# A change to a kernel

A Trainium2 kernel in raw Bass. Each change is traced through the code before it is run; then its result is given, and at the end why.

## The kernel

This version passes the check below. Parts that the changes do not touch are left out, as marked.

~~~python
from contextlib import ExitStack
import concourse.bass as bass
# ... lines 3 to 8 stand in the diff
EXPSET = "natural_log_exp_and_others"
def wait(eng, sem, value):
    if value > 0:
        eng.wait_ge(sem, value)
def group_norm_scale(vec, pe, act, nc, s, stats, nstat, tmp, psum, quad, eps, scale, bias):
    own, dev, mean_g, var_g = tmp[:, 0:2], tmp[:, 2:3], tmp[:, 3:4], tmp[:, 4:5]
    lg, half = tmp[:, 5:6], tmp[:, 6:7]
    v, p, a = s
    def vector_steps(v0, p0, a0):
        nc.vector.bn_aggr(own, stats.rearrange("p n s -> p (n s)")).then_inc(v, 1)
        vec.wait_ge(p, p0 + 1)
        nc.vector.tensor_copy(mean_g, psum[:, 0:1]).then_inc(v, 1)
        vec.wait_ge(v, v0 + 2)
        nc.vector.tensor_sub(dev, own[:, 0:1], mean_g).then_inc(v, 1)
        vec.wait_ge(v, v0 + 3)
        nc.vector.tensor_mul(dev, dev, dev).then_inc(v, 1)
# ... lines 25 to 27 left out
        nc.vector.tensor_scalar(var_g, psum[:, 1:2], eps, None, ALU.add).then_inc(v, 1)
        vec.wait_ge(a, a0 + 2)
        nc.vector.tensor_mul(lg, half, half).then_inc(v, 1)
        vec.wait_ge(v, v0 + 7)
        nc.vector.tensor_mul(lg, lg, var_g).then_inc(v, 1)
        vec.wait_ge(v, v0 + 8)
        nc.vector.tensor_scalar(lg, lg, -0.5, 1.5, ALU.mult, ALU.add).then_inc(v, 1)
        vec.wait_ge(v, v0 + 9)
        nc.vector.tensor_mul(scale, lg, half).then_inc(v, 1)
        vec.wait_ge(v, v0 + 10)
        nc.vector.tensor_scalar(bias, mean_g, scale, -1.0, ALU.mult, ALU.mult).then_inc(v, 1)
    def tensor_steps(v0, p0, a0):
        pe.wait_ge(v, v0 + 1)
        nc.tensor.matmul(psum[:, 0:1], quad, own[:, 0:1], start=True, stop=True).then_inc(p, 1)
        pe.wait_ge(v, v0 + 5)
        nc.tensor.matmul(psum[:, 1:2], quad, dev, start=True, stop=True).then_inc(p, 1)
    def scalar_steps(v0, p0, a0):
        act.wait_ge(v, v0 + 6)
        nc.scalar.activation(lg, var_g, ACT.Ln).then_inc(a, 1)
        act.wait_ge(a, a0 + 1)
        nc.scalar.activation(half, lg, ACT.Exp, scale=-0.5).then_inc(a, 1)
    return vector_steps, tensor_steps, scalar_steps
GN_V, GN_P, GN_A = 11, 2, 2
def build(nc, x, win, wout, xpw, dtw, cw, cols, alog, wqkv, wo2, temp, quad_d, pick_d, sel_d, selb_d,
          ident_d, out):
    B, C, H, W = x.shape
    T = H * W
    ROWS = 8
    N = ROWS * W
    CPB = H // ROWS
    NCH = B * CPB
    XT = C // P
    K = win.shape[0]
    NT = NCH * K
    R = dtw.shape[0]
    NS = 4
    PW = W + 2
    XTR = x.rearrange("b (p t) h w -> b p t (h w)", t=XT)
    OUTR = out.rearrange("b (p t) h w -> b p t (h w)", t=XT)
# ... lines 67 to 72 stand in the diff
        quad = sbk("quad", [P, P])
        gsc = sbk("gsc", [P, 2 * B])
        gbi = sbk("gbi", [P, 2 * B])
# ... lines 76 to 82 stand in the diff
        layer0(nc, shared)
        layer1(nc, shared)
def layer0(nc, g):
    (B, C, T, N, ROWS, W, CPB, NCH, XT, K, NT, R, NS, PW) = (
        g[n] for n in "B C T N ROWS W CPB NCH XT K NT R NS PW".split())
    XTR, x1_d, woc_d, bc_d = g["XTR"], g["x1_d"], g["woc_d"], g["bc_d"]
    quad, gsc, gbi, stats1, gtmp = g["quad"], g["gsc"], g["gbi"], g["stats1"], g["gtmp"]
    DI = K * P
    with ExitStack() as ctx:
        def sb(name, shape):
            return ctx.enter_context(nc.sbuf_tensor(name, shape, F32))
        cwt = sb("conv_w", [P, K, 9])
        colt = sb("cols", [P, 5, K])
        At = sb("A", [P, K * NS])
        xpt = sb("xproj_w", [P, K, R + 2 * NS])
        dtt = sb("dt_w", [64 + R, DI // 2])
# ... lines 99 to 102 left out
        with ExitStack() as c0:
            NXR = 4
            xs = c0.enter_context(nc.sbuf_tensor("xstage", [P, NXR, T], F32))
            stats0 = c0.enter_context(nc.sbuf_tensor("stats0", [P, B, CPB * XT, 6], F32))
            wst = c0.enter_context(nc.sbuf_tensor("wstage", [P, K, C], F32))
            wsg = c0.enter_context(nc.sbuf_tensor("wscaled", [P, K, C], F32))
            avg = c0.enter_context(nc.sbuf_tensor("avg", [P, P], F32))
            pm = c0.enter_context(nc.psum_tensor("pm", [P, 2, 512], F32))
            pb = c0.enter_context(nc.psum_tensor("pb", [P, 512], F32))
            pg = c0.enter_context(nc.psum_tensor("pg", [P, 512], F32))
            s_par = c0.enter_context(nc.semaphore("s_par"))
            s_wst = c0.enter_context(nc.semaphore("s_wst"))
            s_xs = [c0.enter_context(nc.semaphore(f"s_xs{n}")) for n in range(NXR)]
            s_st = c0.enter_context(nc.semaphore("s_st"))
            s_gv = c0.enter_context(nc.semaphore("s_gv"))
            s_gp = c0.enter_context(nc.semaphore("s_gp"))
            s_ga = c0.enter_context(nc.semaphore("s_ga"))
            s_set = c0.enter_context(nc.semaphore("s_set"))
            s_wsg = c0.enter_context(nc.semaphore("s_wsg"))
            s_cm = c0.enter_context(nc.semaphore("s_colmean"))
            s_bmp = c0.enter_context(nc.semaphore("s_bmp"))
            s_cen = c0.enter_context(nc.semaphore("s_cen"))
            s_wod = c0.enter_context(nc.semaphore("s_wod"))
            s_A = c0.enter_context(nc.semaphore("s_A"))
            H2 = C // 2
            params = [(cwt[:], g["cw"]), (colt[:], g["cols"]), (At[:], g["alog"]), (xpt[:], g["xpw"]),
                      (dtt[0:R, :], g["dtw"][:, 0:DI // 2]), (dtt[64:64 + R, :], g["dtw"][:, DI // 2:DI]),
                      (quad[:], g["quad_d"]), (pick[:], g["pick_d"])]
            NB = T // 512
            with nc.Block() as block:
                @block.sync
                def _(sp):
                    for dst, src in params:
                        sp.dma_start(dst, src).then_inc(s_par, 16)
                    for n in range(B * XT):
                        b, t = divmod(n, XT)
                        wait(sp, s_st, NB * (n - NXR + 1))
                        sp.dma_start(xs[:, n % NXR, :], XTR[b, :, t, :]).then_inc(s_xs[n % NXR], 16)
# ... lines 141 to 143 left out
                    for m in range(XT):
                        sp.dma_start(woc_d[m], wsg[:, :, m * P:(m + 1) * P]).then_inc(s_wod, 16)
                    sp.wait_ge(s_wod, 16 * XT)
                def steps(b):
                    return group_norm_scale(nc.vector, nc.tensor, nc.scalar, nc, (s_gv, s_gp, s_ga),
                                            stats0[:, b], NB * XT, gtmp, pg, quad[:], 1e-5,
                                            gsc[:, b:b + 1], gbi[:, b:b + 1])
                @block.vector
                def _(vec):
                    nc.vector.memset(avg[:], 1.0 / DI).then_inc(s_set, 1)
                    nc.vector.memset(ones32[:], 1.0).then_inc(s_set, 1)
                    for n in range(B * XT):
                        b, t = divmod(n, XT)
# ... lines 157 to 160 left out
                    vec.wait_ge(s_par, 16 * len(params))
                    vec.wait_ge(s_st, NB * B * XT)
                    for b in range(B):
                        v0, p0, a0 = b * GN_V, b * GN_P, b * GN_A
                        wait(vec, s_gv, v0)
                        steps(b)[0](v0, p0, a0)
# ... lines 167 to 173 left out
                    nc.vector.tensor_copy(bm[:], pb[:, 0:XT]).then_inc(s_set, 1)
                @block.scalar
                def _(act):
                    nc.scalar.preload_act_table_set(EXPSET)
                    act.wait_ge(s_par, 16 * len(params))
# ... lines 179 to 182 left out
                    for k in range(K):
                        nc.scalar.activation(wsg[:, k, :], wst[:, k, :], ACT.Copy,
                                             scale=lng[:, k:k + 1]).then_inc(s_wsg, 1)
# ... lines 186 to 188 left out
                def _(pe):
                    pe.wait_ge(s_set, 1)
                    pe.wait_ge(s_wsg, K)
                    for h in range(2):
                        for k in range(K):
                            last = nc.tensor.matmul(pm[:, h, 0:H2], avg[:], wsg[:, k, h * H2:(h + 1) * H2],
                                                    start=(k == 0), stop=(k == K - 1))
                        last.then_inc(s_cm, 1)
                    for m in range(XT):
                        for k in range(K):
                            last = nc.tensor.matmul(pb[:, m:m + 1], wst[:, k, m * P:(m + 1) * P],
                                                    lnb[:, k:k + 1], start=(k == 0), stop=(k == K - 1))
                    last.then_inc(s_bmp, 1)
                    for b in range(B):
                        steps(b)[1](b * GN_V, b * GN_P, b * GN_A)
        NW, NO, NV, NX, NG = 2, 2, 3, 2, 3
        NU = 3 * K + 4
        HALF = K // 2
        WR = sb("win_ring", [P, NW, XT, P])
        OR = sb("wout_ring", [P, NO, HALF, P])
# ... lines 209 to 213 left out
        XN = sb("xn", [P, XT, N + W])
# ... lines 215 to 229 left out
        def ps(name, shape):
            return ctx.enter_context(nc.psum_tensor(name, shape, F32))
# ... lines 232 to 235 left out
        def sem(name):
            return ctx.enter_context(nc.semaphore(name))
        s_win = [sem(f"s_win{n}") for n in range(NW)]
        s_wor = [sem(f"s_wor{n}") for n in range(NO)]
        s_xin, s_bw, s_b, s_c = sem("s_xin"), sem("s_bw"), [sem("s_b0"), sem("s_b1")], sem("s_c")
        s_xrl = [sem(f"s_xrl{n}") for n in range(NX)]
        s_xrs = [sem(f"s_xrs{n}") for n in range(NX)]
        (s_xn, s_inp, s_row, s_rowev, s_vev, s_hin, s_hout, s_tap0, s_tap, s_silu, s_xp, s_xd, s_dt,
# ... lines 244 to 246 left out
         s_zero, s_wp, s_wm, s_oa) = (sem("q_" + n) for n in (
# ... lines 248 to 280 left out
        def cols_of(c):
            k = c % CPB
            lo = 0 if k == 0 else (ROWS * k + 1) * W
            hi = T if k == CPB - 1 else (ROWS * (k + 1) + 1) * W
# ... lines 285 to 292 left out
        def load_x(eng, c):
            lo, hi = cols_of(c)
            wait(eng, s_inp, K * c)
            eng.dma_start(XN[:, :, 0:hi - lo], XTR[c // CPB, :, :, lo:hi]).then_inc(s_xin, 16)
        with nc.Block() as block:
# ... lines 298 to 354 left out
            def _(pe):
                def in_proj(i):
                    c, j = divmod(i, K)
                    lo, hi = cols_of(c)
# ... lines 359 to 363 left out
                    if c % CPB == 0:
                        off = W
                        for t in range(XT):
                            last = nc.tensor.matmul(p_in[:, 0:W], WR[:, i % NW, t, :], XN[:, t, 0:W],
# ... lines 368 to 371 left out
                    for t in range(XT):
                        last = nc.tensor.matmul(p_in[:, 0:n], WR[:, i % NW, t, :], XN[:, t, off:off + n],
                                                start=(t == 0), stop=(t == XT - 1))
                    last.then_inc(s_inp, 1)
                for S in range(SLOTS):
# ... lines 377 to 385 left out
                    if c is not None:
# ... lines 387 to 391 left out
                        for k in range(h * HALF, (h + 1) * HALF):
                            last = nc.tensor.matmul(p_op[:], OR[:, e % NO, k - h * HALF, :], ucol(c * K + k),
# ... lines 394 to 411 left out
                    for q in range(3):
# ... lines 413 to 417 left out
                        for k in range(4 * q, 4 * q + 4):
                            last = nc.tensor.matmul(p_ms[0:R + 2 * NS, :], xpt[:, k, :], ucol(c * K + k),
# ... lines 420 to 433 left out
            def _(act):
                nc.scalar.preload_act_table_set(EXPSET)
                act.wait_ge(s_pad, 1)
                def load_norm(c):
                    lo, hi = cols_of(c)
# ... lines 439 to 443 left out
                def decay(i, n):
# ... lines 445 to 447 left out
                    nc.scalar.activation(decays[e % NDA], RR[:, i % 2, :], ACT.Exp,
                                         scale=At[:, j * NS + n:j * NS + n + 1]).then_inc(s_da, 1)
# ... lines 450 to 468 left out
                for S in range(SLOTS):
# ... lines 470 to 513 left out
                    if c is not None:
                        act.wait_ge(s_mean, c + 1)
                        nc.scalar.activation(MS[:], p_ms[:], ACT.Square).then_inc(s_msq, 1)
# ... lines 517 to 521 left out
                    if i is not None:
# ... lines 523 to 528 left out
                        nc.scalar.activation(rows(p_cv[:]), win_view(i, 1, 1), ACT.Identity,
                                             bias=convb[:, j:j + 1], scale=cwt[:, j, 4:5]).then_inc(s_tap0, 1)
                    c = chunk_at(S, S_LN + 1)
                    if c is not None:
# ... lines 533 to 536 left out
                        nc.scalar.activation(RS[:], RS[:], ACT.Exp, scale=-0.5).then_inc(s_rs0, 1)
                    c = chunk_at(S, S_LN - 1)
                    if c is not None:
                        act.wait_ge(s_ln, K * (c + 1))
                        nc.scalar.activation(LS[:], p_ln[:], ACT.Copy).then_inc(s_ls, 1)
# ... lines 542 to 544 left out
            def _(pool):
# ... lines 546 to 548 left out
                for S in range(SLOTS):
                    i = tile(S, L_Y)
                    if i is not None:
                        gi = G[:, i % NG]
                        pool.wait_ge(s_cm, i + 1)
                        nc.gpsimd.tensor_tensor(gi[:, 0:2], gi[:, 0:2], gi[:, 2:4], ALU.add).then_inc(s_ns1, 1)
                    i = tile(S, L_CH)
                    if i is not None:
# ... lines 557 to 559 left out
                        nc.gpsimd.tensor_tensor(TM[:], EE[:], TM[:], ALU.subtract).then_inc(s_w1, 1)
                        nc.gpsimd.tensor_tensor(RR[:, h, :], RR[:, h, :], LL[:], ALU.add).then_inc(s_w3, 1)
                        pool.wait_ge(s_w1, i + 1)
                        pool.wait_ge(s_w3, i + 1)
                        nc.gpsimd.tensor_tensor(RR[:, h, :], RR[:, h, :], TM[:], ALU.add).then_inc(s_delta, 1)
                        pool.wait_ge(s_delta, i + 1)
                        wait(pool, s_dbu, i)
                        nc.gpsimd.tensor_tensor(DU[:], RR[:, h, :], ucol(i), ALU.mult).then_inc(s_du, 1)
# ... lines 568 to 570 left out
                        nc.gpsimd.tensor_tensor(G[:, i % NG], DU[:].unsqueeze(1).broadcast_to([P, NS, N]),
                                                BB[:, c % 2], ALU.mult).then_inc(s_dbu, 1)
# ... lines 573 to 579 left out
                    if c is not None:
                        pool.wait_ge(s_var, c + 1)
                        nc.gpsimd.tensor_scalar(MS[:], MS[:], 0.0, 1e-5, ALU.max, ALU.add).then_inc(s_vare, 1)
                        pool.wait_ge(s_rs0, c + 1)
                        for q, (o, a, b2) in enumerate(((LS, RS, RS), (LS, LS, MS), (LS, None, None), (RS, RS, LS))):
# ... lines 585 to 588 left out
                            else:
                                op = nc.gpsimd.tensor_tensor(o[:], a[:], b2[:], ALU.mult)
                            op.then_inc(s_nt if q < 3 else s_rstd, 1)
            @block.vector
            def _(vec):
                def scan(i, n):
                    c, j = divmod(i, K)
# ... lines 596 to 603 left out
                    nc.vector.tensor_tensor_scan(gn, decays[e % NDA], gn, init, ALU.mult, ALU.add)\
# ... lines 605 to 608 left out
                def times_c(i):
# ... lines 610 to 612 left out
                    nc.vector.tensor_tensor(gi, gi, CB[:], ALU.mult).then_inc(s_cm, 1)
                def tap(i, q):
                    dy, dx = TAPS[q]
                    c, j = divmod(i, K)
# ... lines 617 to 621 left out
                    if q == len(TAPS) - 1:
                        dst = ucol(i)
                        if i >= NU:
                            cf, jf = divmod(i - NU, K)
                            vec.wait_ge(s_op, 2 * XT * cf + 2 * XT - (1 if jf < HALF else 0))
                    nc.vector.scalar_tensor_tensor(rows(dst), win_view(i, dy, dx),
                                                   cwt[:, j, 3 * dy + dx:3 * dy + dx + 1],
                                                   rows(p_cv[:]), ALU.mult, ALU.add).then_inc(s_tap, 1)
                def skip_add(i):
                    vec.wait_ge(s_ns1, i + 1)
                    vec.wait_ge(s_du, i + 1)
                    nc.vector.scalar_tensor_tensor(ucol(i), ucol(i), Dp[:, i % K:i % K + 1], G[:, i % NG, 0, :],
                                                   ALU.mult, ALU.add).then_inc(s_ns2, 1)
                def last_add(i):
                    vec.wait_ge(s_ns2, i + 1)
                    nc.vector.tensor_tensor(ucol(i), ucol(i), G[:, i % NG, 1, :], ALU.add).then_inc(s_y, 1)
                def scale_out(r):
                    vec.wait_ge(s_op, 2 * r + 2)
                    vec.wait_ge(s_rstd, r // XT + 1)
                    nc.vector.tensor_tensor(p_op[:], p_op[:], RS[:], ALU.mult).then_inc(s_oa, 1)
                def residual_add(r):
# ... lines 643 to 645 left out
                    nc.vector.scalar_tensor_tensor(XR[:, r % NX, :], p_op[:], bm[:, m:m + 1], XR[:, r % NX, :],
                                                   ALU.add, ALU.add).then_inc(s_ov, 1)
                for S in range(SLOTS):
                    a, b, y, r = tile(S, L_SCAN), tile(S, L_CONV), tile(S, L_Y), out_at(S, S_OV)
                    c = chunk_at(S, S_LN + 1)
                    if c is not None:
                        vec.wait_ge(s_e2, c + 1)
                        nc.vector.tensor_tensor(MS[:], p_ms[:], MS[:], ALU.subtract).then_inc(s_var, 1)
# ... lines 654 to 663 left out
                        keep_state(a)
                    if b is not None:
                        tap(b, 4)
                    if b is not None:
                        for n in range(5, len(TAPS)):
                            tap(b, n)
                    if a is not None:
                        times_c(a)
                    if y is not None:
                        skip_add(y)
                        last_add(y)
                    r = out_at(S, S_OV + 1)
                    if r is not None:
                        c, m = divmod(r, XT)
                        bb, k = divmod(c, CPB)
                        vec.wait_ge(s_ov, r + 1)
# ... lines 680 to 700 stand in the diff
        small = sb("small", [P, 8, XT])
        tmpc = sb("tmpc", [P, XT])
        sel = sb("sel", [P, XT, NH])
        lsel = sb("lsel", [P, XT, NH])
        selb = sb("selb", [NH, C])
        ident = sb("ident", [P, P])
# ... lines 707 to 875 stand in the diff
                    nc.vector.tensor_scalar(small[:, 0, :], small[:, 0, :], 1e-24, None, ALU.max).then_inc(s_n2, 1)
                    vec.wait_ge(s_n2, 4 * b + 2)
                    nc.vector.reciprocal(small[:, 1, :], small[:, 0, :]).then_inc(s_n2, 1)
                    vec.wait_ge(s_n2, 4 * b + 3)
                    nc.vector.tensor_mul(small[:, 6, :], small[:, 1, :], tmpc[:]).then_inc(s_n2, 1)
                    vec.wait_ge(s_n2, 4 * b + 4)
# ... lines 882 to 921 stand in the diff
                    nc.vector.tensor_mul(small[:, 2, :], small[:, 2, :], small[:, 4, :]).then_inc(s_fin, 1)
                    vec.wait_ge(s_fin, f0 + 4)
                    nc.vector.tensor_scalar(small[:, 3, :], small[:, 2, :], -1.0, -1.0, ALU.mult, ALU.add)\
# ... lines 925 to 939 stand in the diff
    from concourse.bass_utils import run_bass_kernel_spmd
    a = {n.replace("L0_conv_", "").replace("L1_conv_", "l1_"): np.asarray(v) for n, v in inputs.items()}
    C, DI = 768, 1536
    XT, K = C // P, DI // P
    NH = a["l1_temp"].shape[0]
    def col(v):
        return v.reshape(K, P).T
    head = np.arange(C) // (C // NH)
    pick = np.zeros((P, 2, P), np.float32)
    pick[:64, 0] = pick[64:, 1] = 1.0 / (32 * DI)
    arrays = {
        "x": a["x"],
        "win": a["in_proj_w"].reshape(K, P, P, XT).transpose(0, 2, 3, 1),
        "wout": a["out_proj_w"].T.reshape(K, P, P, XT).transpose(1, 0, 3, 2).reshape(P, K, C),
        "xpw": a["x_proj_w"].T.reshape(K, P, -1).transpose(1, 0, 2),
        "dtw": a["dt_w"][0].T,
        "cw": a["conv_w"].reshape(K, P, 9).transpose(1, 0, 2),
        "cols": np.stack([col(a["conv_b"]), col(a["dt_b"][0]), col(a["D_param"][0]), col(a["ln_g"]),
                          col(a["ln_b"])], axis=1),
        "alog": a["A_log"][0].reshape(K, P, -1).transpose(1, 0, 2).reshape(P, -1),
        "wqkv": a["l1_W_qkv"].T.reshape(P, XT, C),
        "wo2": a["l1_W_out"].T.reshape(XT, P, P, XT).transpose(1, 0, 3, 2).reshape(P, XT, C),
        "temp": a["l1_temp"][head, 0].reshape(XT, P).T,
        "quad_d": np.kron(np.eye(P // 4), np.full((4, 4), 0.25)).astype(np.float32),
        "pick_d": pick,
        "sel_d": (head.reshape(XT, P).T[:, :, None] == np.arange(NH)).astype(np.float32),
        "selb_d": (np.arange(NH)[:, None] == head).astype(np.float32),
        "ident_d": np.eye(P, dtype=np.float32),
# ... lines 968 to 970 left out
    args = [nc.dram_tensor(n, v.shape, mybir.dt.from_np(v.dtype), kind="ExternalInput").ap()
            for n, v in arrays.items()]
    out = nc.dram_tensor("out", a["x"].shape, F32, kind="ExternalOutput").ap()
# ... lines 974 to 976 left out
~~~

## The check

Each version is built for the chip and then run in the instruction-level simulator with its race detector on. The run must end, and the outputs must be finite and agree with the reference within bounds. A version can fail by a data race, a semaphore race, a deadlock, NaN or inf, wrong values, a read of memory that it has not written, or a refusal by the build. The simulator fills memory that was never written with NaN and refuses most reads of bytes that still belong to an earlier tile. The race detector takes semaphore waits and drains, with what follows from them, as order. Queue order serves between TensorE's matmuls and transposes, except in the row-tile case below; on another engine it does not order a compute instruction's write after an earlier compute instruction's read, whatever the distance. It also counts as data races, when nothing orders them, two engines on one PSUM bank and 32-partition quadrant, reads included; two matmuls from different row tiles of one tiling mode into one bank and quadrant; and two Pool instructions in which different Q7 cores both read or both write the same 16 partitions, the cores being counted from each operand's start partition. A wait on an engine's compute instruction covers its earlier compute instructions. Most reads of SBUF or PSUM bytes last written under another tensor's name are refused, padding included.

## Change 1, to the kernel above

~~~diff
--- before.py
+++ after.py
@@ -3,6 +3,7 @@
 from concourse import mybir
 from concourse.alu_op_type import AluOpType as ALU
 F32 = mybir.dt.float32
+F32R = mybir.dt.float32r
 ACT = mybir.ActivationFunctionType
 AX = mybir.AxisListType
 P = 128
@@ -67,6 +68,7 @@
     x1_d = nc.dram_tensor("x1_scratch", [B, P, XT, T], F32).ap()
     woc_d = nc.dram_tensor("wout_scratch", [XT, P, K, P], F32).ap()
     bc_d = nc.dram_tensor("bc_scratch", [NCH, 2 * NS, N], F32).ap()
+    ws_d = nc.dram_tensor("wsplit_scratch", [2, XT, P, 2, C], F32).ap()
     with ExitStack() as keep:
         def sbk(name, shape):
             return keep.enter_context(nc.sbuf_tensor(name, shape, F32))
@@ -76,7 +78,7 @@
         stats1 = sbk("stats1", [P, B, CPB * XT, 6])
         gtmp = sbk("gtmp", [P, 8])
         shared = dict(B=B, C=C, T=T, N=N, ROWS=ROWS, W=W, CPB=CPB, NCH=NCH, XT=XT, K=K, NT=NT, R=R, NS=NS, PW=PW,
-                      XTR=XTR, OUTR=OUTR, x1_d=x1_d, woc_d=woc_d, bc_d=bc_d, quad=quad, gsc=gsc, gbi=gbi,
+                      XTR=XTR, OUTR=OUTR, x1_d=x1_d, woc_d=woc_d, bc_d=bc_d, ws_d=ws_d, quad=quad, gsc=gsc, gbi=gbi,
                       stats1=stats1, gtmp=gtmp, win=win, wout=wout, xpw=xpw, dtw=dtw, cw=cw, cols=cols,
                       alog=alog, wqkv=wqkv, wo2=wo2, temp=temp, quad_d=quad_d, pick_d=pick_d, sel_d=sel_d,
                       selb_d=selb_d, ident_d=ident_d)
@@ -680,21 +682,20 @@
                         nc.vector.bn_stats(stats1[:, bb, m * CPB + k, :], XR[:, r % NX, :]).then_inc(s_bn, 1)
 def layer1(nc, g):
     (B, C, T, N, CPB, XT) = (g[n] for n in "B C T N CPB XT".split())
-    x1_d, OUTR = g["x1_d"], g["OUTR"]
+    x1_d, ws_d, OUTR = g["x1_d"], g["ws_d"], g["OUTR"]
     quad, gsc, gbi, stats1, gtmp = g["quad"], g["gsc"], g["gbi"], g["stats1"], g["gtmp"]
     NH = 12
     TB = N // P
+    NR = 4
     with ExitStack() as ctx:
-        def sb(name, shape):
-            return ctx.enter_context(nc.sbuf_tensor(name, shape, F32))
-        def ps(name, shape):
-            return ctx.enter_context(nc.psum_tensor(name, shape, F32))
-        WQ = sb("wqkv", [P, XT, C])
-        WO = sb("wo", [P, XT, C])
-        WA = sb("wo_attn", [P, XT, C])
+        def sb(name, shape, dtype=F32):
+            return ctx.enter_context(nc.sbuf_tensor(name, shape, dtype))
+        WX = sb("w_split", [P, XT, 2, C], F32R)
+        WS = sb("wo_split", [P, 2, C], F32R)
+        WR = sb("wo_raw", [P, C])
+        XH = sb("x_split", [P, NR, 2, N], F32R)
         XC = sb("xc", [P, 2, XT, N])
         WW = sb("w_all", [P, XT, T])
-        W2 = sb("w_sq", [P, XT, N])
         JK = sb("junk", [P, 2, N])
         n2 = sb("n2", [P, XT, CPB])
         dn = sb("dn", [P, XT, CPB])
@@ -707,169 +708,268 @@
         mx = sb("mx", [P, 4, TB])
         lz = sb("lz", [P, TB, NH])
         pi = sb("pi", [P, TB, NH])
-        PT = sb("pi_t", [NH, N])
+        PT = sb("pi_t", [NH, 2, N])
         sh = sb("sh", [NH, CPB + 1])
-        p_w = ps("p_w", [P, 2, N])
-        p_lg = ps("p_lg", [P, N])
-        p_pt = ps("p_pt", [P, N])
-        p_pb = ps("p_pb", [P, 2, N])
-        p_sm = ps("p_sm", [P, N])
+        banks = ctx.enter_context(nc.psum_tensor("banks", [P, 8, N], F32))
+        p_w, p_pb = banks[:, 0:XT, :], banks[:, 0:2, :]
+        p_lg, p_pt = banks[:, 6, :], banks[:, 7, :]
+        p_sm, p_sh = banks[:, 7, :], banks[:, 6, :]
         def sem(name):
             return ctx.enter_context(nc.semaphore(name))
         s_par, s_gv, s_gp, s_ga = sem("t_par"), sem("t_gv"), sem("t_gp"), sem("t_ga")
         s_xl = [sem("t_xl0"), sem("t_xl1")]
         s_os = [sem("t_os0"), sem("t_os1")]
-        (s_xn, s_qk, s_cp, s_ss, s_n2, s_lsel, s_w2, s_lg, s_mx, s_lz, s_ez, s_pi, s_tp, s_pt, s_pb, s_q,
-         s_dn, s_sp, s_fin, s_wa, s_o, s_oe, s_sh) = (sem("t_" + n) for n in (
-             "xn qk cp ss n2 lsel w2 lg mx lz ez pi tp pt pb q dn sp fin wa o oe sh").split())
-        params = [(WQ[:], g["wqkv"]), (WO[:], g["wo2"]), (tmpc[:], g["temp"]), (sel[:], g["sel_d"]),
-                  (selb[:], g["selb_d"]), (ident[:], g["ident_d"])]
+        s_wx = [sem(f"t_wx{q}") for q in range(XT)]
+        (s_wq, s_wh, s_wl, s_wor, s_oh, s_ol, s_wos, s_wqs, s_hi, s_lo, s_mm, s_acc, s_ev,
+         s_xn, s_ss, s_n2, s_lsel, s_w2, s_lg, s_mx, s_lz, s_ez, s_pi, s_tp, s_pt, s_pb, s_q,
+         s_dn, s_sp, s_fin, s_sh) = (sem("t_" + n) for n in (
+             "wq wh wl wor oh ol wos wqs hi lo mm acc ev "
+             "xn ss n2 lsel w2 lg mx lz ez pi tp pt pb q dn sp fin sh").split())
+        params = [(tmpc[:], g["temp"]), (sel[:], g["sel_d"]), (selb[:], g["selb_d"]), (ident[:], g["ident_d"])]
         NP_ = 16 * len(params)
         NM, NF = 3, 6
         def steps(b):
             return group_norm_scale(nc.vector, nc.tensor, nc.scalar, nc, (s_gv, s_gp, s_ga),
                                     stats1[:, b], CPB * XT, gtmp, p_sm, quad[:], 1e-5,
                                     gsc[:, B + b:B + b + 1], gbi[:, B + b:B + b + 1])
+        def wait_used(eng, h):
+            if h >= 0:
+                u, q = divmod(h, XT)
+                if q == XT - 1:
+                    eng.wait_ge(s_acc, XT * (u + 1))
+                else:
+                    eng.wait_ge(s_mm, (XT - 1) * u + q + 1)
+        def hi(h):
+            return XH[:, h % NR, 0, :]
+        def lo(h):
+            return XH[:, h % NR, 1, :]
+        def f32(ap):
+            return ap.bitcast(F32)
         with nc.Block() as block:
-            def store(sp, b, k):
-                cc = b * CPB + k
-                sp.wait_ge(s_oe, XT * (cc + 1))
-                sp.dma_start(OUTR[b, :, :, k * N:(k + 1) * N], XC[:, k % 2]).then_inc(s_os[k % 2], 16)
             @block.sync
             def _(sp):
+                def store(b, k):
+                    u = (2 * b + 1) * CPB + k
+                    sp.wait_ge(s_ev, XT * (u + 1))
+                    sp.dma_start(OUTR[b, :, :, k * N:(k + 1) * N], XC[:, k % 2]).then_inc(s_os[k % 2], 16)
+                def load_weights(b, ph):
+                    for q in range(XT):
+                        wait_used(sp, XT * ((2 * b + ph) * CPB - 1) + q)
+                        sp.dma_start(f32(WX[:, q]), ws_d[ph, q]).then_inc(s_wx[q], 16)
+                sp.dma_start(WW[:, :, 0:C], g["wqkv"]).then_inc(s_wq, 16)
                 for dst, src in params:
                     sp.dma_start(dst, src).then_inc(s_par, 16)
                 for b in range(B):
-                    for ph in range(2):
-                        for k in range(CPB):
-                            u = (2 * b + ph) * CPB + k
-                            cc = b * CPB + k
-                            if k >= 2:
-                                if ph == 0:
-                                    sp.wait_ge(s_qk, XT * (cc - 1))
-                                else:
-                                    sp.wait_ge(s_os[u % 2], 16 * ((b * CPB + k - 2) // 2 + 1))
-                            elif ph == 1:
-                                sp.wait_ge(s_qk, XT * (b * CPB + CPB))
-                            elif b > 0:
-                                sp.wait_ge(s_os[u % 2], 16 * (b * CPB // 2))
-                            sp.dma_start(XC[:, u % 2], x1_d[b, :, :, k * N:(k + 1) * N]).then_inc(s_xl[u % 2], 16)
-                            if ph == 1 and k >= 1:
-                                store(sp, b, k - 1)
-                    store(sp, b, CPB - 1)
+                    for k in range(CPB):
+                        u = 2 * b * CPB + k
+                        if k >= 2:
+                            sp.wait_ge(s_lo, XT * (u - 1))
+                        elif b:
+                            sp.wait_ge(s_os[k], 16 * (b * CPB // 2))
+                        sp.dma_start(XC[:, u % 2], x1_d[b, :, :, k * N:(k + 1) * N]).then_inc(s_xl[u % 2], 16)
+                        if b == 0:
+                            q = k - 1
+                            if k == 1:
+                                sp.wait_ge(s_wh, XT)
+                                sp.wait_ge(s_wl, XT)
+                                for q2 in range(XT):
+                                    sp.dma_start(ws_d[0, q2], f32(WX[:, q2])).then_inc(s_wqs, 16)
+                            if 0 <= q < XT:
+                                wait(sp, s_oh, q)
+                                wait(sp, s_ol, q)
+                                sp.dma_start(WR[:], g["wo2"][:, q, :]).then_inc(s_wor, 16)
+                            if 0 < q <= XT:
+                                sp.wait_ge(s_oh, q)
+                                sp.wait_ge(s_ol, q)
+                                sp.dma_start(ws_d[1, q - 1], f32(WS[:])).then_inc(s_wos, 16)
+                    if b == 0:
+                        sp.wait_ge(s_wqs, 16 * XT)
+                        sp.wait_ge(s_wos, 16 * XT)
+                    load_weights(b, 1)
+                    for k in range(CPB):
+                        u = (2 * b + 1) * CPB + k
+                        if k < 2:
+                            sp.wait_ge(s_dn, XT * (b * CPB + CPB - 1 + k))
+                        else:
+                            sp.wait_ge(s_os[u % 2], 16 * ((b * CPB + k - 2) // 2 + 1))
+                        sp.dma_start(XC[:, u % 2], x1_d[b, :, :, k * N:(k + 1) * N]).then_inc(s_xl[u % 2], 16)
+                        if k >= 1:
+                            store(b, k - 1)
+                    if b < B - 1:
+                        load_weights(b + 1, 0)
+                    store(b, CPB - 1)
                 for n in range(2):
                     sp.wait_ge(s_os[n], 16 * (B * CPB // 2))
             @block.tensor
             def _(pe):
+                def product(b, ph, k):
+                    u = (2 * b + ph) * CPB + k
+                    for q in range(XT):
+                        h = XT * u + q
+                        if u == 0:
+                            pe.wait_ge(s_wl, q + 1)
+                        elif k == 0:
+                            pe.wait_ge(s_wx[q], 16 * (2 * b + ph))
+                        pe.wait_ge(s_lo, h + 1)
+                        for m in range(XT):
+                            if q == 0:
+                                wait(pe, s_ev, XT * (u - 1) + m + 1)
+                            cols = slice(m * P, (m + 1) * P)
+                            nc.tensor.matmul(p_w[:, m, :], WX[:, q, 0, cols], hi(h), start=(q == 0), stop=False)
+                            nc.tensor.matmul(p_w[:, m, :], WX[:, q, 0, cols], lo(h), start=False, stop=False)
+                            last = nc.tensor.matmul(p_w[:, m, :], WX[:, q, 1, cols], hi(h),
+                                                    start=False, stop=(q == XT - 1))
+                            if q == XT - 1:
+                                last.then_inc(s_acc, 1)
+                        if q < XT - 1:
+                            last.then_inc(s_mm, 1)
+                for b in range(B):
+                    steps(b)[1](b * GN_V, b * GN_P, b * GN_A)
                 pe.wait_ge(s_par, NP_)
                 for b in range(B):
-                    steps(b)[1](b * GN_V, b * GN_P, b * GN_A)
-                for b in range(B):
-                    wait(pe, s_oe, XT * CPB * b)
                     for k in range(CPB):
-                        cc = b * CPB + k
-                        u = 2 * b * CPB + k
-                        pe.wait_ge(s_xn, cc + 1)
-                        for t in range(XT):
-                            n = XT * cc + t
-                            wait(pe, s_cp, n - 1)
-                            for q in range(XT):
-                                last = nc.tensor.matmul(p_w[:, n % 2, :], WQ[:, q, t * P:(t + 1) * P],
-                                                        XC[:, u % 2, q, :], start=(q == 0), stop=(q == XT - 1))
-                            last.then_inc(s_qk, 1)
+                        product(b, 0, k)
                     pe.wait_ge(s_lsel, b + 1)
-                    for k in range(CPB):
-                        cc = b * CPB + k
-                        pe.wait_ge(s_w2, cc + 1)
+                    def logits(cc, blocks):
+                        pe.wait_ge(s_w2, XT * (cc + 1))
                         wait(pe, s_lz, cc)
-                        for tb in range(TB):
+                        for tb in blocks:
                             for t in range(XT):
                                 last = nc.tensor.matmul(p_lg[:, tb * NH:(tb + 1) * NH],
-                                                        W2[:, t, tb * P:(tb + 1) * P], lsel[:, t, :],
+                                                        XC[:, cc % 2, t, tb * P:(tb + 1) * P], lsel[:, t, :],
                                                         start=(t == 0), stop=(t == XT - 1))
-                        last.then_inc(s_lg, 1)
-                        pe.wait_ge(s_pi, cc + 1)
-                        wait(pe, s_pt, cc)
-                        for tb in range(TB):
-                            last = nc.tensor.transpose(p_pt[0:NH, tb * P:(tb + 1) * P], pi[:, tb, :], ident[:])
-                        last.then_inc(s_tp, 1)
+                        if blocks[-1] == TB - 1:
+                            last.then_inc(s_lg, 1)
+                    def broadcast(cc, t):
+                        n = XT * cc + t
                         pe.wait_ge(s_pt, cc + 1)
-                        for t in range(XT):
-                            n = XT * cc + t
-                            wait(pe, s_q, n - 1)
-                            wait(pe, s_dn, n - 1)
-                            nc.tensor.matmul(p_pb[:, n % 2, :], selb[:, t * P:(t + 1) * P], PT[:],
-                                             start=True, stop=True).then_inc(s_pb, 1)
+                        wait(pe, s_q, n - 1)
+                        wait(pe, s_dn, n - 1)
+                        nc.tensor.matmul(p_pb[:, n % 2, :], selb[:, t * P:(t + 1) * P], PT[:, cc % 2, :],
+                                         start=True, stop=True).then_inc(s_pb, 1)
+                    for k in range(-1, CPB):
+                        cc = b * CPB + k
+                        more = k + 1 < CPB
+                        if k >= 0:
+                            for t in range(4):
+                                broadcast(cc, t)
+                        if more:
+                            logits(cc + 1, range(0, TB // 2))
+                        if k >= 0:
+                            broadcast(cc, 4)
+                        if more:
+                            logits(cc + 1, range(TB // 2, TB))
+                        if k >= 0:
+                            broadcast(cc, 5)
+                        if more:
+                            pe.wait_ge(s_pi, cc + 2)
+                            wait(pe, s_pt, cc + 1)
+                            for tb in range(TB):
+                                last = nc.tensor.transpose(p_pt[0:NH, tb * P:(tb + 1) * P], pi[:, tb, :], ident[:])
+                            last.then_inc(s_tp, 1)
                     pe.wait_ge(s_sh, b + 1)
                     for t in range(XT):
-                        last = nc.tensor.matmul(p_sm[:, 8 + t:9 + t], selb[:, t * P:(t + 1) * P],
+                        last = nc.tensor.matmul(p_sh[:, 64 + t:65 + t], selb[:, t * P:(t + 1) * P],
                                                 sh[:, CPB:CPB + 1], start=True, stop=True)
                     last.then_inc(s_sp, 1)
-                    pe.wait_ge(s_wa, XT * (b + 1))
                     for k in range(CPB):
-                        cc = b * CPB + k
-                        for m in range(XT):
-                            n = XT * cc + m
-                            wait(pe, s_oe, n - 1)
-                            for q in range(XT):
-                                last = nc.tensor.matmul(p_w[:, n % 2, :], WA[:, q, m * P:(m + 1) * P],
-                                                        WW[:, q, k * N:(k + 1) * N],
-                                                        start=(q == 0), stop=(q == XT - 1))
-                            last.then_inc(s_o, 1)
+                        product(b, 1, k)
             @block.scalar
             def _(act):
                 nc.scalar.preload_act_table_set(EXPSET)
+                act.wait_ge(s_wq, 16)
+                for q in range(XT):
+                    nc.scalar.activation(WX[:, q, 0, :], WW[:, q, 0:C], ACT.Copy).then_inc(s_wh, 1)
                 for b in range(B):
                     steps(b)[2](b * GN_V, b * GN_P, b * GN_A)
                 for b in range(B):
                     act.wait_ge(s_gv, GN_V * B)
-                    for k in range(CPB + 1):
-                        cc = b * CPB + k
-                        if k < CPB:
-                            u = 2 * b * CPB + k
-                            act.wait_ge(s_xl[u % 2], 16 * (u // 2 + 1))
-                            o = XC[:, u % 2]
-                            nc.scalar.activation(o, o, ACT.Identity, bias=gbi[:, B + b:B + b + 1],
-                                                 scale=gsc[:, B + b:B + b + 1]).then_inc(s_xn, 1)
-                        if k >= 1:
-                            for t in range(XT):
-                                n = XT * (cc - 1) + t
-                                act.wait_ge(s_cp, n + 1)
-                                wait(act, s_ss, n - 1)
-                                nc.scalar.activation(JK[:, n % 2, :], WW[:, t, (k - 1) * N:k * N], ACT.Square,
-                                                     accum_out=n2[:, t, k - 1:k]).then_inc(s_ss, 1)
+                    def squares(k, t):
+                        n = XT * (b * CPB + k) + t
+                        act.wait_ge(s_ev, XT * (2 * b * CPB + k) + t + 1)
+                        wait(act, s_ss, n - 1)
+                        nc.scalar.activation(JK[:, n % 2, :], WW[:, t, k * N:(k + 1) * N], ACT.Square,
+                                             accum_out=n2[:, t, k:k + 1]).then_inc(s_ss, 1)
                     for k in range(CPB):
                         cc = b * CPB + k
-                        wait(act, s_lg, cc)
-                        wait(act, s_dn, XT * cc)
-                        act.wait_ge(s_cp, XT * CPB * (b + 1))
-                        nc.scalar.activation(W2[:], WW[:, :, k * N:(k + 1) * N], ACT.Square).then_inc(s_w2, 1)
+                        u = 2 * b * CPB + k
+                        act.wait_ge(s_xl[u % 2], 16 * (u // 2 + 1))
+                        o = XC[:, u % 2]
+                        nc.scalar.activation(o, o, ACT.Identity, bias=gbi[:, B + b:B + b + 1],
+                                             scale=gsc[:, B + b:B + b + 1]).then_inc(s_xn, 1)
+                        act.wait_ge(s_xn, cc + 1)
+                        def round_x(t):
+                            wait_used(act, XT * u + t - NR)
+                            nc.scalar.activation(hi(XT * u + t), XC[:, u % 2, t, :], ACT.Copy).then_inc(s_hi, 1)
+                        for t in range(NR - 1):
+                            round_x(t)
+                        for t in range(XT):
+                            if k >= 1:
+                                squares(k - 1, t)
+                            if NR - 2 <= t < XT - 1:
+                                round_x(t + 1)
+                        if b == 0 and 1 <= k <= XT:
+                            act.wait_ge(s_wor, 16 * k)
+                            wait(act, s_wos, 16 * (k - 1))
+                            nc.scalar.activation(WS[:, 0, :], WR[:], ACT.Copy).then_inc(s_oh, 1)
+                    for t in range(XT):
+                        squares(CPB - 1, t)
+                    act.wait_ge(s_lo, XT * (2 * b + 1) * CPB)
+                    for k in range(CPB):
+                        cc = b * CPB + k
+                        wait(act, s_lg, cc - 1)
+                        for t in range(XT):
+                            if k >= 2:
+                                act.wait_ge(s_dn, XT * (cc - 2) + t + 1)
+                            nc.scalar.activation(XC[:, k % 2, t, :], WW[:, t, k * N:(k + 1) * N], ACT.Square)\
+                              .then_inc(s_w2, 1)
                         act.wait_ge(s_lz, cc + 1)
                         nc.scalar.activation(lz[:], lz[:], ACT.Exp).then_inc(s_ez, 1)
                         act.wait_ge(s_tp, cc + 1)
-                        wait(act, s_pb, XT * cc)
-                        nc.scalar.activation(PT[:], p_pt[0:NH, :], ACT.Copy, accum_out=sh[:, k:k + 1])\
+                        wait(act, s_pb, XT * (cc - 1))
+                        nc.scalar.activation(PT[:, k % 2, :], p_pt[0:NH, :], ACT.Copy, accum_out=sh[:, k:k + 1])\
                           .then_inc(s_pt, 1)
                     act.wait_ge(s_fin, NF * (b + 1))
-                    for q in range(XT):
-                        wait(act, s_o, XT * CPB * b)
-                        nc.scalar.activation(WA[:, q, :], WO[:, q, :], ACT.Copy, scale=small[:, 5, q:q + 1])\
-                          .then_inc(s_wa, 1)
+                    for k in range(CPB):
+                        u = (2 * b + 1) * CPB + k
+                        for t in range(XT):
+                            wait_used(act, XT * u + t - NR)
+                            nc.scalar.activation(hi(XT * u + t), WW[:, t, k * N:(k + 1) * N], ACT.Copy,
+                                                 scale=small[:, 5, t:t + 1]).then_inc(s_hi, 1)
             @block.vector
             def _(vec):
+                vec.wait_ge(s_wq, 16)
+                for q in range(XT):
+                    vec.wait_ge(s_wh, q + 1)
+                    nc.vector.tensor_sub(WX[:, q, 1, :], WW[:, q, 0:C], f32(WX[:, q, 0, :])).then_inc(s_wl, 1)
                 for b in range(B):
                     wait(vec, s_gv, GN_V * b)
                     steps(b)[0](b * GN_V, b * GN_P, b * GN_A)
                 vec.wait_ge(s_par, NP_)
                 for b in range(B):
+                    def keep_w(k, t):
+                        n = XT * (2 * b * CPB + k) + t
+                        vec.wait_ge(s_acc, n + 1)
+                        if n == 0:
+                            vec.wait_ge(s_wl, XT)
+                        nc.vector.tensor_copy(WW[:, t, k * N:(k + 1) * N], p_w[:, t, :]).then_inc(s_ev, 1)
+                    def rest_of_x(k, t):
+                        h = XT * (2 * b * CPB + k) + t
+                        vec.wait_ge(s_hi, h + 1)
+                        nc.vector.tensor_sub(lo(h), XC[:, k % 2, t, :], f32(hi(h))).then_inc(s_lo, 1)
                     for k in range(CPB):
-                        cc = b * CPB + k
-                        for t in range(XT):
-                            n = XT * cc + t
-                            vec.wait_ge(s_qk, n + 1)
-                            if b:
-                                vec.wait_ge(s_o, XT * CPB * b)
-                            nc.vector.tensor_copy(WW[:, t, k * N:(k + 1) * N], p_w[:, n % 2, :]).then_inc(s_cp, 1)
+                        for t in range(NR - 1):
+                            rest_of_x(k, t)
+                        if k:
+                            for t in range(XT):
+                                keep_w(k - 1, t)
+                        for t in range(NR - 1, XT):
+                            rest_of_x(k, t)
+                        if b == 0 and 1 <= k <= XT:
+                            vec.wait_ge(s_oh, k)
+                            nc.vector.tensor_sub(WS[:, 1, :], WR[:], f32(WS[:, 0, :])).then_inc(s_ol, 1)
+                    for t in range(XT):
+                        keep_w(CPB - 1, t)
                     vec.wait_ge(s_ss, XT * CPB * (b + 1))
                     nc.vector.reduce_sum(small[:, 0, :], n2[:], AX.X).then_inc(s_n2, 1)
                     vec.wait_ge(s_n2, 4 * b + 1)
@@ -882,40 +982,51 @@
                     wait(vec, s_lg, CPB * b)
                     nc.vector.tensor_tensor(lsel[:], sel[:], small[:, 6, :].unsqueeze(2).broadcast_to([P, XT, NH]),
                                             ALU.mult).then_inc(s_lsel, 1)
-                    for k in range(CPB):
-                        cc = b * CPB + k
-                        m0 = NM * cc
-                        lg = p_lg[:, 0:TB * NH].rearrange("p (t h) -> p t h", h=NH)
+                    lg = p_lg[:, 0:TB * NH].rearrange("p (t h) -> p t h", h=NH)
+                    def less_max(cc):
                         vec.wait_ge(s_lg, cc + 1)
                         nc.vector.tensor_reduce(mx[:, 0, :], lg, AX.X, ALU.max).then_inc(s_mx, 1)
-                        vec.wait_ge(s_mx, m0 + 1)
+                        vec.wait_ge(s_mx, NM * cc + 1)
                         wait(vec, s_pi, cc)
                         nc.vector.tensor_tensor(lz[:], lg, mx[:, 0, :].unsqueeze(2).broadcast_to([P, TB, NH]),
                                                 ALU.subtract).then_inc(s_lz, 1)
+                    def over_sum(cc):
                         vec.wait_ge(s_ez, cc + 1)
                         nc.vector.reduce_sum(mx[:, 1, :], lz[:], AX.X).then_inc(s_mx, 1)
-                        vec.wait_ge(s_mx, m0 + 2)
+                        vec.wait_ge(s_mx, NM * cc + 2)
                         nc.vector.reciprocal(mx[:, 2, :], mx[:, 1, :]).then_inc(s_mx, 1)
-                        vec.wait_ge(s_mx, m0 + 3)
+                        vec.wait_ge(s_mx, NM * cc + 3)
                         wait(vec, s_tp, cc)
                         nc.vector.tensor_tensor(pi[:], lz[:], mx[:, 2, :].unsqueeze(2).broadcast_to([P, TB, NH]),
                                                 ALU.mult).then_inc(s_pi, 1)
-                        for t in range(XT):
-                            n = XT * cc + t
-                            vec.wait_ge(s_pb, n + 1)
-                            wait(vec, s_dn, n - 1)
-                            nc.vector.tensor_tensor_reduce(out=JK[:, n % 2, :], in0=W2[:, t, :], in1=p_pb[:, n % 2, :],
-                                                           scale=1.0, scalar=0.0, op0=ALU.mult, op1=ALU.add,
-                                                           accum_out=dn[:, t, k:k + 1]).then_inc(s_dn, 1)
-                            o = WW[:, t, k * N:(k + 1) * N]
-                            nc.vector.tensor_tensor(o, o, p_pb[:, n % 2, :], ALU.mult).then_inc(s_q, 1)
+                    def weigh(cc, t):
+                        n, k = XT * cc + t, cc % CPB
+                        vec.wait_ge(s_pb, n + 1)
+                        wait(vec, s_dn, n - 1)
+                        nc.vector.tensor_tensor_reduce(out=JK[:, n % 2, :], in0=XC[:, k % 2, t, :],
+                                                       in1=p_pb[:, n % 2, :], scale=1.0, scalar=0.0, op0=ALU.mult,
+                                                       op1=ALU.add, accum_out=dn[:, t, k:k + 1]).then_inc(s_dn, 1)
+                        o = WW[:, t, k * N:(k + 1) * N]
+                        nc.vector.tensor_tensor(o, o, p_pb[:, n % 2, :], ALU.mult).then_inc(s_q, 1)
+                    for k in range(-1, CPB):
+                        cc = b * CPB + k
+                        if k >= 0:
+                            for t in range(XT - 1):
+                                weigh(cc, t)
+                        if k + 1 < CPB:
+                            less_max(cc + 1)
+                        if k >= 0:
+                            weigh(cc, XT - 1)
+                        if k + 1 < CPB:
+                            over_sum(cc + 1)
                     vec.wait_ge(s_pt, CPB * (b + 1))
                     nc.vector.reduce_sum(sh[:, CPB:CPB + 1], sh[:, 0:CPB], AX.X).then_inc(s_sh, 1)
                     f0 = NF * b
                     vec.wait_ge(s_dn, XT * CPB * (b + 1))
                     nc.vector.reduce_sum(small[:, 2, :], dn[:], AX.X).then_inc(s_fin, 1)
                     vec.wait_ge(s_sp, b + 1)
-                    nc.vector.tensor_scalar(small[:, 3, :], p_sm[:, 8:8 + XT], 1e-8, None, ALU.add).then_inc(s_fin, 1)
+                    nc.vector.tensor_scalar(small[:, 3, :], p_sh[:, 64:64 + XT], 1e-8, None, ALU.add)\
+                      .then_inc(s_fin, 1)
                     vec.wait_ge(s_fin, f0 + 2)
                     nc.vector.reciprocal(small[:, 4, :], small[:, 3, :]).then_inc(s_fin, 1)
                     vec.wait_ge(s_fin, f0 + 3)
@@ -925,15 +1036,29 @@
                       .then_inc(s_fin, 1)
                     vec.wait_ge(s_fin, f0 + 5)
                     nc.vector.reciprocal(small[:, 5, :], small[:, 3, :]).then_inc(s_fin, 1)
-                    for k in range(CPB):
-                        cc = b * CPB + k
+                    vec.wait_ge(s_fin, f0 + 6)
+                    vec.wait_ge(s_q, XT * CPB * (b + 1))
+                    def rest_of_q(k, t):
+                        h = XT * ((2 * b + 1) * CPB + k) + t
+                        vec.wait_ge(s_hi, h + 1)
+                        nc.vector.scalar_tensor_tensor(lo(h), WW[:, t, k * N:(k + 1) * N], small[:, 5, t:t + 1],
+                                                       f32(hi(h)), ALU.mult, ALU.subtract).then_inc(s_lo, 1)
+                    def add_out(k, m):
                         u = (2 * b + 1) * CPB + k
                         vec.wait_ge(s_xl[u % 2], 16 * (u // 2 + 1))
-                        for m in range(XT):
-                            n = XT * cc + m
-                            vec.wait_ge(s_o, n + 1)
-                            o = XC[:, u % 2, m, :]
-                            nc.vector.tensor_tensor(o, o, p_w[:, n % 2, :], ALU.add).then_inc(s_oe, 1)
+                        vec.wait_ge(s_acc, XT * u + m + 1)
+                        o = XC[:, u % 2, m, :]
+                        nc.vector.tensor_tensor(o, o, p_w[:, m, :], ALU.add).then_inc(s_ev, 1)
+                    for k in range(CPB):
+                        for t in range(NR - 1):
+                            rest_of_q(k, t)
+                        if k:
+                            for m in range(XT):
+                                add_out(k - 1, m)
+                        for t in range(NR - 1, XT):
+                            rest_of_q(k, t)
+                    for m in range(XT):
+                        add_out(CPB - 1, m)
 def kernel(**inputs):
     import numpy as np
     import concourse.bacc as bacc
~~~

### Trace

**Step 1. Hunks in order.**
- `F32R` is added.
- DRAM `ws_d` [2, XT, P, 2, C] is added and passed in `shared`.
- layer1 tensors: `WQ/WO/WA/W2` go. `WX`, `WS`, `XH` (F32R) and `WR` come. `XC` also holds the squares. `PT` gets two slots.
- PSUM: one tensor `banks`. `p_w` is banks 0-5, `p_pb` 0-1, `p_lg` and `p_sh` 6, `p_pt` and `p_sm` 7.
- Semaphores: 13 new ones and `s_wx[0..5]`; `qk cp wa o oe` go.
- SP, PE, Act and Vec bodies: both 768x768 products become three float32r matmuls on a hi/lo split, and the attention loop is skewed by one chunk.

**Step 2. Shapes and space.** `banks` fills eight 2 KiB banks if N=512, so W=64, TB=4, XT=6. CPB is taken as 8 (T=4096), which `1 <= k <= XT` and `0 < q <= XT` need. Removed bytes per partition: 3·18432 + 12288 = 67584. Added: WX 36864, WS 6144, WR 3072, XH 16384, PT 2048 = 64512. The space shrinks. The semaphore tuple has 31 names on the left and 31 words on the right.

**Step 3. Are the first weights in place?** SP loads `WW[:, :, 0:C]` (`s_wq`). Act waits 16 and writes `WX[:, q, 0]`; Vec waits `s_wh` q+1 and writes `WX[:, q, 1]`. PE at u=0 waits `s_wl` q+1, which carries `s_wh`. `keep_w` later overwrites WW columns 0:768: `if n == 0: vec.wait_ge(s_wl, XT)` orders that write after Vec's reads and, through `s_wh`, Act's.

**Step 4. The spill of wo through WR and WS.** SP k=1 loads WR q=0. Act k=1 waits `s_wor` 16 and writes WS hi; Vec waits `s_oh` 1 and writes lo. SP k=2 waits `s_oh` and `s_ol` 1, loads WR q=1, stores `ws_d[1,0]`. Act k=2 waits `s_wor` 32 and `s_wos` 16, so WS is free. Last trip: Act k=6 waits `s_wor` 96; SP issued that at k=6 after `s_oh` 5. SP k=7 stores `ws_d[1,5]` after `s_oh` 6. Each load and store is serialized, so no two DMAs in flight can fill one of these counts. The six `ws_d[0]` stores share `s_wqs`, awaited only in full at 96.

**Step 5. Reloading WX.** `load_weights(0,1)` waits for `wait_used` of u=7: `s_mm >= 35+q+1`, and for q=5 `s_acc >= 48`. PE increments `s_mm` five times and `s_acc` six times per u, which agrees. The earlier stores reading WX are closed by `s_wqs`. PE waits `16 * (2 * b + ph)`: 16, 32, 48 for (0,1), (1,0), (1,1), matching the DMA counts.

**Step 6. The XH ring.** h uses slot h%4. Act waits on h-4's matmuls before hi; Vec waits `s_hi` h+1 before lo, inheriting that wait. PE waits `s_lo` h+1. First reuse: h=4 waits `s_mm >= 1`. At k=1, h=9 waits use of h=5, `s_acc >= 6`. PE reaches q=5 of u=0 because Vec's k=0 finished all six `rest_of_x`, so there is no cycle. Act's `squares(0,0)` wants `s_ev` 1; Vec first needs hi 6..8, which Act has issued before any square.

**Step 7. Product banks.** At q=0 PE waits `s_ev >= 6(u-1)+m+1` before starting bank m, and Vec reads bank m only after `s_acc` for that m. Does banks 0-1 as `p_pb` collide with `keep_w`? PE passes `s_lsel`, which Vec increments after its last `keep_w`. Going back, PE passes `s_sh` after Vec's last `weigh`. Bank 6 is likewise closed: `p_sh` is written after `s_sh`. Bank 7: GN reads precede everything behind `s_pi`; transposes wait `s_pt` for Act's reads.

**Step 8. Skewed attention loop.** k=-1: PE logits(0), Vec `less_max(0)`, Act Exp, Vec `over_sum(0)`, PE transpose, Act PT slot 0. k=0: PE broadcasts 0-3, then needs `s_w2` 12. Act at chunk 1 writes XC slot 1 needing only `s_lg >= 0`, so it arrives. Vec weighs 0-4, and PE's broadcast 4 lies before the second half of the logits. `less_max(1)` gets `s_lg` 2; broadcast 5 needs `s_q` 4; `over_sum(1)` then feeds the transposes. The last trip drops the `more` parts on both sides.

**Step 9. Storage reused there.** XC slot at chunk 2: Act waits `s_dn` of chunk 0 (Vec) and `s_lg >= 1` (PE). PT slot: `s_pb >= 6(cc-1)` covers chunk cc-2. `lz` overwrite waits `s_pi cc`; `pi` overwrite waits `s_tp`. `mx[:, 0]` is rewritten after its old reader, because `over_sum` waited on `s_ez`, which followed `s_lz`. JK passes from Act to Vec by the `s_ss` wait and back through `s_fin`.

**Step 10. XC DMA.** Phase 0 waits `s_lo 6(u-1)`, covering both readers of u-2. Phase 1, k=0 waits `s_dn` 42: chunk 6, slot 0's last; k=1 waits 48. Then `s_os` governs: k=2 waits 16, the store of k=0, issued at k=1. SP's `load_weights(b+1,0)` before the last store waits on PE only; the last products need `add_out(6)`, whose XC load is already issued. No cycle.

**Step 11. Values in phase 1.** hi is WW·small5 rounded; lo is `WW*small5 - hi` after `s_hi`. Act's read of `small[:, 5]` and weighted WW follows `s_fin`, behind all Vec weighing; Vec itself waits `s_fin f0+6` and `s_q`. The scale moves from the wo row to the matching WW row, the same contraction index, so the sum is unchanged. The dropped term lo·lo is tiny.

**Step 12. Legality.** float32r writes come from Act and Vec into SBUF. The Trainium skill's DMA page says a cast is limited to SWDGE and that a float32r destination always casts; `f32(WX[:, q])` bitcasts the SBUF side to F32, so SP issues a plain copy. The bytes reloaded were rounded before being stored. Whether the build objects to a float32r matmul operand whose last writer is an F32 DMA, the Trainium skill does not say. That stays the residual doubt. Each output is 512 columns, one bank.

**Step 13. Weighing.** No unordered access, missed count or cycle turned up. The riskiest new access is the XC reuse for squares, closed by `act.wait_ge(s_dn, XT * (cc - 2) + t + 1)` with `wait(act, s_lg, cc - 1)`. The forecast is a pass, with a build refusal over float32r as the leading alternative.

Verdict before the run: it passes the check (chance of passing: 80 in 100).

### Result

The version passed the check.

## Why change 1 passed

A near version deadlocked:

~~~text
DeadlockException: Deadlock detected!
simulate(): machine quiescent with 48 timeline(s) still parked — deadlock:
  core 0 I-27459: parked on SemWait { wait: SyncWait { sync_type: semaphore, id: 197, ant_name: Some("t_oh"), wait_mode: sem_ge_imm, wait_value: Some(1), wait_reg: None }, receive_overhead_ns: 0 }
  core 0 I-27754: parked on SemWait { wait: SyncWait { sync_type: semaphore, id: 205, ant_name: Some("t_ev"), wait_mode: sem_ge_imm, wait_value: Some(1), wait_reg: None }, receive_overhead_ns: 29 }
~~~

From that version to this one:

~~~diff
--- before.py
+++ after.py
@@ -899,9 +899,14 @@
                                              scale=gsc[:, B + b:B + b + 1]).then_inc(s_xn, 1)
                         act.wait_ge(s_xn, cc + 1)
-                        for t in range(XT):
+                        def round_x(t):
                             wait_used(act, XT * u + t - NR)
                             nc.scalar.activation(hi(XT * u + t), XC[:, u % 2, t, :], ACT.Copy).then_inc(s_hi, 1)
+                        for t in range(NR - 1):
+                            round_x(t)
+                        for t in range(XT):
                             if k >= 1:
                                 squares(k - 1, t)
+                            if NR - 2 <= t < XT - 1:
+                                round_x(t + 1)
                         if b == 0 and 1 <= k <= XT:
                             act.wait_ge(s_wor, 16 * k)
~~~

The tightest place is phase 0, `k` = 1, where ScalarE and VectorE wait on each other. VectorE runs `rest_of_x(1, t)` for t = 0, 1, 2 before `keep_w(0, 0)`, so it needs `s_hi` 7, 8 and 9 before `s_ev` can reach 1. ScalarE's `squares(0, 0)` waits for `s_ev` 1. In this version `for t in range(NR - 1): round_x(t)` issues hi 6, 7 and 8 before any square; the ring waits there need only `s_mm` 3, 4 and 5, from the first product. `keep_w(0, 0)` then follows.

The near version issued hi 6 and then `squares(0, 0)`. `s_hi` stopped at 7, VectorE needed 8, and `s_ev` stayed 0. The message shows a wait for `t_ev` at 1. That fits the square, and equally TensorE's `wait(pe, s_ev, XT * (u - 1) + m + 1)` at `u` = 1, `m` = 0, which is stuck on the same count. `t_oh` at 1 follows: ScalarE never reached the `WS` write. That parked wait is likely SP's at `k` = 2, since VectorE would still be on `s_hi`; the message names neither engine, and prints only two of 48 parked timelines.

The rule comes from the code and the message: a wait on an in-order queue must not precede the increments its producer needs first. The near version's cycle of waits would hang a chip as well; not run.

The trace in hindsight. The forecast was right. Step 6 decided it: "Vec first needs hi 6..8, which Act has issued before any square" is the exact order whose absence deadlocked the near version. Step 13 called the `XC` reuse riskiest, while the near run shows the tight spot was step 6's. Step 2's CPB of 8 and step 5's use of `b` = 1 rest on input shapes that are not printed. Step 12's doubt, float32r matmul operands reloaded by an F32 DMA, is settled for this build and simulator only.

To carry over. When two in-order queues feed each other through a ring and one runs several ring steps before releasing the other, count on the first pipelined trip how many increments each issues before its first wait on the other.
